# Late expert sums of the last two units: sharing the work between the scalar and vector engines, with the matmul order and warm-up matmuls rearranged

A Trainium2 kernel in raw Bass, reviewed for correctness before it was run.

## The reference

~~~python
import numpy as np
import jax
import jax.numpy as jnp
def _softmax(x, axis=-1):
    return jax.nn.softmax(x, axis=axis)
def _gelu(x):
    return jax.nn.gelu(x, approximate=True)
def _silu(x):
    return jax.nn.silu(x)
def _sigmoid(x):
    return jax.nn.sigmoid(x)
def _layernorm(x, axis=-1, eps=1e-05):
    m = jnp.mean(x, axis=axis, keepdims=True)
    v = jnp.var(x, axis=axis, keepdims=True)
    return (x - m) / jnp.sqrt(v + eps)
def _scatter_add(tgt, idx, src, axis=0):
    return tgt.at[idx].add(src)
def _segment_sum(src, seg, n):
    return jax.ops.segment_sum(src, seg, n)
kernel_name = 'mk_adaln_d1_jaxref_r8_660649'
def setup_inputs(seed: int=0):
    np.random.seed(seed)
    _w = jnp.asarray
    def _L0_attn_setup():
        import jax, jax.numpy as jnp
        import numpy as np
        B, L, C = (4, 128, 128)
        H = 8
        D = C // H
        MAX_SAMPLES = 32
        HALF_S = MAX_SAMPLES // 2
        S = 2 * HALF_S + 1
        K = 64
        MAX_FREQ = 16.0
        MIN_FREQ = 1.0
        def _silu(v):
            return v * jax.nn.sigmoid(v)
        key = jax.random.key(seed)
        ks = jax.random.split(key, 6)
        x = jax.random.normal(ks[0], (B, L, C), dtype=jnp.float32)
        wave_w = jax.random.normal(ks[1], (2 * H, C), dtype=jnp.float32) * 0.02
        wave_b = jnp.zeros((2 * H,), dtype=jnp.float32)
        kernel_w = jax.random.normal(ks[2], (H * K, C), dtype=jnp.float32) * (0.1 / np.sqrt(C))
        kernel_b = jnp.zeros((H * K,), dtype=jnp.float32)
        out_w = jax.random.normal(ks[3], (C, C), dtype=jnp.float32) * (0.1 / np.sqrt(C))
        return {'x': x, 'wave_w': wave_w, 'wave_b': wave_b, 'kernel_w': kernel_w, 'kernel_b': kernel_b, 'out_w': out_w}
    _L0_attn_in = _L0_attn_setup()
    def _L0_ffn_setup():
        import jax, jax.numpy as jnp
        import numpy as np
        TOP_K = 2
        key = jax.random.key(seed)
        ks = jax.random.split(key, 5)
        B, S, H, E = (2, 128, 128, 8)
        return {'hidden_states': jax.random.normal(ks[0], (B, S, H), dtype=jnp.float32), 'router_w': jax.random.normal(ks[1], (E, H), dtype=jnp.float32) * 0.02, 'router_b': jax.random.normal(ks[2], (E,), dtype=jnp.float32) * 0.02, 'expert_w': jax.random.normal(ks[3], (E, H, H), dtype=jnp.float32) * 0.02, 'expert_b': jax.random.normal(ks[4], (E, H), dtype=jnp.float32) * 0.02}
    _L0_ffn_in = _L0_ffn_setup()
    _L0_c = _w((lambda *s: np.random.randn(*s).astype(np.float32) * 0.05)(16, 128))
    _L0_wmod = _w((lambda *s: np.random.randn(*s).astype(np.float32) * 0.05)(128, 6 * 128) * 128 ** (-0.5))
    _d = {'L0_attn_x': _L0_attn_in['x'], 'L0_attn_wave_w': _L0_attn_in['wave_w'], 'L0_attn_wave_b': _L0_attn_in['wave_b'], 'L0_attn_kernel_w': _L0_attn_in['kernel_w'], 'L0_attn_kernel_b': _L0_attn_in['kernel_b'], 'L0_attn_out_w': _L0_attn_in['out_w'], 'L0_ffn_router_w': _L0_ffn_in['router_w'], 'L0_ffn_router_b': _L0_ffn_in['router_b'], 'L0_ffn_expert_w': _L0_ffn_in['expert_w'], 'L0_ffn_expert_b': _L0_ffn_in['expert_b'], 'L0_c': _L0_c, 'L0_wmod': _L0_wmod}
    _x0 = _d['L0_attn_x']
    _d['L0_attn_x'] = jax.random.normal(jax.random.fold_in(jax.random.key(seed), 1), (16, 256, 128), dtype=_x0.dtype)
    del _x0
    return _d
def reference(L0_attn_x, L0_attn_wave_w, L0_attn_wave_b, L0_attn_kernel_w, L0_attn_kernel_b, L0_attn_out_w, L0_ffn_router_w, L0_ffn_router_b, L0_ffn_expert_w, L0_ffn_expert_b, L0_c, L0_wmod):
    def _L0_attn_ref(x, wave_w, wave_b, kernel_w, kernel_b, out_w):
        import jax, jax.numpy as jnp
        import numpy as np
        B, L, C = (4, 128, 128)
        H = 8
        D = C // H
        MAX_SAMPLES = 32
        HALF_S = MAX_SAMPLES // 2
        S = 2 * HALF_S + 1
        K = 64
        MAX_FREQ = 16.0
        MIN_FREQ = 1.0
        def _silu(v):
            return v * jax.nn.sigmoid(v)
        Bb, Ll, Cc = x.shape
        wave = _silu(x @ wave_w.T + wave_b).reshape(Bb, Ll, 2, H)
        freq = jax.nn.sigmoid(wave[:, :, 0, :]) * (MAX_FREQ - MIN_FREQ) + MIN_FREQ
        phase = jnp.tanh(wave[:, :, 1, :]) * MAX_FREQ
        freq_avg = freq.mean(axis=-1)
        phase_avg = phase.mean(axis=-1)
        kernel = _silu(x @ kernel_w.T + kernel_b).reshape(Bb, Ll, H, K)
        w = kernel[:, :, :, :S]
        s_idx = jnp.arange(S, dtype=x.dtype) - HALF_S
        base = jnp.arange(Ll, dtype=x.dtype)
        pos = base[None, :, None] + s_idx[None, None, :] * freq_avg[:, :, None] + phase_avg[:, :, None]
        pos = jnp.clip(pos, 0.0, Ll - 1.0)
        lo = jnp.floor(pos).astype(jnp.int32)
        hi = jnp.minimum(lo + 1, Ll - 1)
        frac = pos - lo.astype(x.dtype)
        xh = x.reshape(Bb, Ll, H, D)
        b_ix = jnp.arange(Bb)[:, None, None]
        g_lo = xh[b_ix, lo]
        g_hi = xh[b_ix, hi]
        g = g_lo + frac[..., None, None] * (g_hi - g_lo)
        out_h = jnp.einsum('blshd,blhs->blhd', g, w)
        out = out_h.reshape(Bb, Ll, Cc)
        return _silu(out @ out_w.T)
    def _L0_ffn_ref(hidden_states, router_w, router_b, expert_w, expert_b):
        import jax, jax.numpy as jnp
        import numpy as np
        TOP_K = 2
        logits = jnp.einsum('bsh,eh->bse', hidden_states, router_w) + router_b
        routing_weights = jax.nn.softmax(logits, axis=-1)
        _, top_k_indices = jax.lax.top_k(routing_weights, TOP_K)
        E = router_w.shape[0]
        mask = jax.nn.one_hot(top_k_indices, E, dtype=hidden_states.dtype).sum(axis=-2)
        out = jnp.einsum('bse,ehd,bsd->bsh', mask, expert_w, hidden_states)
        out = out + jnp.einsum('bse,eh->bsh', mask, expert_b)
        return out
    x = L0_attn_x
    mod = (_silu(L0_c) @ L0_wmod).reshape(L0_c.shape[0], 6, 1, -1)
    sa, ca, ga, sb, cb, gb = (mod[:, 0], mod[:, 1], mod[:, 2], mod[:, 3], mod[:, 4], mod[:, 5])
    ga = (2 * (ga >= 0) - 1) * jnp.maximum(jnp.abs(ga), 0.25)
    gb = (2 * (gb >= 0) - 1) * jnp.maximum(jnp.abs(gb), 0.25)
    h = _layernorm(x, axis=-1) * (1 + ca) + sa
    x = x + ga * _L0_attn_ref(h, L0_attn_wave_w, L0_attn_wave_b, L0_attn_kernel_w, L0_attn_kernel_b, L0_attn_out_w)
    h = _layernorm(x, axis=-1) * (1 + cb) + sb
    x = x + gb * _L0_ffn_ref(h, L0_ffn_router_w, L0_ffn_router_b, L0_ffn_expert_w, L0_ffn_expert_b)
    return x
_drawn_inputs = setup_inputs
def setup_inputs(seed=0):
    import zlib
    import numpy as np
    out = dict(_drawn_inputs(seed))
    spreads = {'L0_attn_wave_b': (0.0, 0.8), 'L0_attn_kernel_b': (0.0, 0.8)}
    factors = {'L0_attn_wave_w': 8.0,
     'L0_attn_kernel_w': 8.0,
     'L0_attn_out_w': 8.0,
     'L0_ffn_router_b': 2.758,
     'L0_ffn_expert_b': 8.0}
    for name, (base, spread) in spreads.items():
        noise = np.random.default_rng([zlib.crc32(name.encode()), seed]).standard_normal(out[name].shape)
        drawn = base * np.exp(spread * noise) if base else spread * noise
        out[name] = jnp.asarray(drawn.astype(out[name].dtype))
    for name, factor in factors.items():
        out[name] = (out[name] * factor).astype(out[name].dtype)
    return out
~~~

## The kernel before

This version passed the check below.

Parts that the change does not touch are left out, as marked.

~~~python
from contextlib import ExitStack
import numpy as np
import concourse.bass as bass
from concourse import mybir
ALU = mybir.AluOpType
ACT = mybir.ActivationFunctionType
AX = mybir.AxisListType
F32 = mybir.dt.float32
BF16 = mybir.dt.bfloat16
I16 = mybir.dt.int16
P = 128
B, L, C = 16, 256, 128
LT = L // P
H, D = 8, 16
S, HALF = 33, 16
E = 8
EM = E - 1
EPS = 1e-5
NP = 3
NW = H * S
HG = 3
NG = -(-H // HG)
UNITS = ((0, 1),) + tuple((i, 2) for i in range(1, B - 1, 2)) + ((B - 1, 1),)
NU = len(UNITS)
BT = 2 * LT
BLK = 6
NB = -(-L // BLK)
SHIFT = 28
STAGES = ((5, 0, 9), (4, 12, 45), (3, 4, 50), (2, 0, 46), (1, 0, 44), (0, 0, 43))
NGRID = 50
WIDE = 64
ROWS = H + 1
RW = ROWS * S
MW = NB * BLK
OVER = MW - L
AW = MW + OVER
END, FAR = 19, 10
FREQ_MID, FREQ_T = 8.5, 7.5
PHASE = 16.0
ROUND = 12582912.0
def constants():
# ... lines 42 to 51 left out
    c["ends"] = np.broadcast_to(np.tile(ends, BT).reshape(1, -1), (P, BT * 2 * END)).astype(np.float32)
    p = np.arange(P, dtype=np.float32)
    c["lcol"] = np.stack([P + p if bt % LT else L - 1 - p for bt in range(BT)], axis=1)
    c["erow"] = np.broadcast_to(np.tile(np.arange(E, dtype=np.float32), NP), (P, NP * E)).copy()
# ... lines 56 to 59 left out
PACKS = {
# ... lines 61 to 68 left out
def build(nc, t):
    ctx = ExitStack()
    with ctx:
        def sb(name, shape, dt=F32):
            return ctx.enter_context(nc.sbuf_tensor(name, shape, dt))
        def bank(name):
            return ctx.enter_context(nc.psum_tensor(name, [P, 512], F32))
        def sem(name):
            return ctx.enter_context(nc.semaphore(name))
# ... lines 78 to 112 left out
        T = [sb(f"T{i}", [P, BT, ROWS, WIDE]) for i in range(2)]
# ... lines 114 to 122 left out
        AT = sb("AT", [P, BT, H, AW])
        A = [sb(f"A{i}", [P, LT, H, L]) for i in range(2)]
# ... lines 125 to 138 left out
        scratch = nc.dram_tensor("mask_rows", (2, EM, BT * P), BF16, kind="Internal").ap()
# ... lines 140 to 155 left out
        v_bs2 = sem("v_bs2"); v_mv2 = sem("v_mv2"); v_ve2 = sem("v_ve2")
        a_mu2 = sem("a_mu2"); a_sq2 = sem("a_sq2"); g_ve2 = sem("g_ve2"); g_rs2 = sem("g_rs2"); a_xn2 = sem("a_xn2")
        v_we = sem("v_we"); g_nm1 = sem("g_nm1"); g_nm2 = sem("g_nm2")
        t_xT = sem("t_xT"); a_hT = sem("a_hT"); t_hb = sem("t_hb"); a_hs = sem("a_hs")
        t_row = sem("t_row"); a_row = sem("a_row"); a_th = sem("a_th")
        v_sum = sem("v_sum"); v_f = sem("v_f"); v_fp = sem("v_fp"); v_inv = sem("v_inv"); v_lin = sem("v_lin"); a_u = sem("a_u"); a_uR = sem("a_uR")
        v_eI = sem("v_eI"); v_sc = sem("v_sc"); v_sf = sem("v_sf"); v_near = sem("v_near")
        v_mask = sem("v_mask"); v_lpe = sem("v_lpe"); v_fe = sem("v_fe"); v_pe = sem("v_pe"); v_kap = sem("v_kap")
        a_abs = sem("a_abs"); a_c = sem("a_c"); v_prod = sem("v_prod")
        v_net = sem("v_net"); v_mult = sem("v_mult"); v_end = sem("v_end"); v_endw = sem("v_endw")
        t_A = sem("t_A"); a_A = sem("a_A"); t_ao = sem("t_ao"); a_ao = sem("a_ao"); t_y = sem("t_y"); a_y = sem("a_y")
        a_g = sem("a_g"); t_g = sem("t_g"); v_x2 = sem("v_x2")
        t_x2T = sem("t_x2T"); a_h2T = sem("a_h2T"); t_lg = sem("t_lg"); v_lg = sem("v_lg")
        v_top = sem("v_top"); v_topi = sem("v_topi"); v_hit = sem("v_hit");
        t_mk = sem("t_mk"); a_mk = sem("a_mk"); t_mb = sem("t_mb"); v_hm = sem("v_hm")
        t_gb = sem("t_gb"); a_gb = sem("a_gb"); v_own = sem("v_own"); t_px = sem("t_px"); v_acc = sem("v_acc"); v_fin = sem("v_fin"); g_sum = sem("g_sum"); g_out = sem("g_out")
        t_moe = sem("t_moe"); a_moe = sem("a_moe"); t_out = sem("t_out"); v_out = sem("v_out")
        block = ctx.enter_context(nc.Block())
        N_ZERO = 5
        LAST = NU - 1
        LATE = NU - 2
        EARLY = 2
        def spread(ap, shape, axis):
            return ap.unsqueeze(axis).to_broadcast(shape)
        def run(i, lag, stage, *args):
            if 0 <= i + lag < NU:
                stage(i + lag, *args)
        def second(i, lag, stage, *args):
            if 0 <= i + lag < NU and UNITS[i + lag][1] == 2:
                stage(i + lag, *args)
        def before(n):
            return UNITS[n][0] if n < NU else B
        def tiles(n):
            return LT * UNITS[n][1]
        def of_x(n):
            return x[:, LT * before(n):LT * before(n) + tiles(n), :]
        def rows_of(name, n):
            i0, ni = UNITS[n]
            return t[name][i0:i0 + ni].rearrange("b (t p) c -> p (b t) c", p=P)
        def h2T_of(n):
            return h2L if n == LAST else h2T
        def mkT_of(n):
            return mkL if n == LAST else mkT
        def four_banks(k):
            return (pT[0], pT[1], pR[0], pR[1])[k % 4]
        LATE_TILES = [(n, bt) for n in (LATE, LAST) for bt in range(tiles(n))]
        NQ = len(LATE_TILES)
        def late_x(q):
            n, bt = LATE_TILES[q]
            return of_x(n)[:, bt, :]
        def late_gate(q):
            n, bt = LATE_TILES[q]
            return gbr[:, before(n) - before(LATE) + bt // LT, :]
        def scale_of(k, n, b):
            return modT[:, k, before(n) + b:before(n) + b + 1]
        def start_of(n, bt, rows):
            if bt % LT == 0:
                return T[n % 2][:, bt, rows, SHIFT + S - 1:SHIFT - 1:-1]
            return T[n % 2][:, bt, rows, SHIFT:SHIFT + S]
        def cells_of(bt):
            return AT[:, bt, :, MW - 1::-1] if bt % LT == 0 else AT[:, bt, :, OVER:AW]
        @block.sync
        def _(sp):
# ... lines 219 to 234 left out
            def masks(n):
# ... lines 236 to 239 left out
                if n >= 2:
                    sp.wait_ge(d_mkb[n % 2], 16 * (n // 2))
                sp.dma_start(scratch[n % 2][:, 0:w], mkT[0:EM, 0:w]).then_inc(d_mk, 16)
                sp.wait_ge(d_mk, 16 * (n + 1))
                if n >= 2:
                    sp.wait_ge(v_hm, before(n - 1))
                sp.dma_start(mkb[n % 2][:, :, 0:w], spread(scratch[n % 2][:, 0:w], [P, EM, w], 0)).then_inc(d_mkb[n % 2], 16)
            def store(n):
                if n < LATE:
                    sp.wait_ge(v_out, n + 1)
                else:
                    sp.wait_ge(g_out, NQ - 1 if n == LAST else tiles(LATE))
                    if n == LAST:
                        sp.wait_ge(v_fin, 3)
                sp.dma_start(rows_of("out", n), of_x(n)).then_inc(d_out, 16)
            for i in range(-2, NU + 2):
# ... lines 256 to 259 left out
        def _(pool):
# ... lines 261 to 263 left out
            for i in range(2):
                nc.gpsimd.memset(hs[i][:, :, :, :], 0.0).then_inc(g_zero, 1)
            pool.wait_ge(g_zero, 1)
            def variance(w, sq, ve, done, count):
                nc.gpsimd.tensor_scalar(ve[:, 0:w], sq[:, 0:w], 1.0 / C, EPS, ALU.mult, ALU.add).then_inc(done, 1)
                pool.wait_ge(done, count)
            def rstd(n, ve, rs, out, mu, nm, last):
                w = tiles(n)
                nc.gpsimd.tensor_tensor(rs[:, 0:w], ve[:, 0:w], mhalf[:, 0:w], ALU.pow).then_inc(out, 1)
                pool.wait_ge(out, n + 1)
                nc.gpsimd.tensor_tensor(nm[:, 0:w], mu[:, 0:w], rs[:, 0:w], ALU.mult).then_inc(last, 1)
            def rstd1(n):
                if n > 0:
                    pool.wait_ge(a_xn1, n)
                if n < EARLY:
                    pool.wait_ge(v_ve1, n + 1)
                else:
                    pool.wait_ge(a_sq1, n - EARLY + 1)
                    variance(tiles(n), sq1, ve1, g_ve1, n - EARLY + 1)
                rstd(n, ve1, rs1, g_rs1, mu1, nm1, g_nm1)
            def rstd2(n):
                if n > 0:
                    pool.wait_ge(a_xn2, n)
                if n < LATE:
                    pool.wait_ge(a_sq2, n + 1)
                    variance(tiles(n), sq2, ve2, g_ve2, n + 1)
                else:
                    pool.wait_ge(v_ve2, n - LATE + 1)
                rstd(n, ve2, rs2, g_rs2, mu2, nm2, g_nm2)
            for i in range(-2, NU + 2):
                run(i, -1, rstd2)
                run(i, 2, rstd1)
            for q in range(NQ - 1):
                pool.wait_ge(v_acc, E * (q + 1))
                if q == 0:
                    pool.wait_ge(a_gb, 1)
                nc.gpsimd.tensor_tensor(acc[:, q, 0, :], acc[:, q, 0, :], acc[:, q, 1, :], ALU.add).then_inc(g_sum, 1)
                pool.wait_ge(g_sum, 2 * q + 1)
                nc.gpsimd.tensor_tensor(acc[:, q, 0, :], acc[:, q, 0, :], late_gate(q), ALU.mult).then_inc(g_sum, 1)
                pool.wait_ge(g_sum, 2 * q + 2)
                nc.gpsimd.tensor_tensor(late_x(q), acc[:, q, 0, :], late_x(q), ALU.add).then_inc(g_out, 1)
        @block.scalar
        def _(act):
            act.dma_start(cT[:, :], t["cT"]).then_inc(d_c, 16)
            act.dma_start(wmod[:, 0:2 * C], t["wmod"][:, 0:2 * C]).then_inc(d_wmod[0], 16)
            act.dma_start(kbl[:, 0:NW + H], t["bias"][:, 0:NW + H].to_broadcast([NP, NW + H])).then_inc(d_kb, 16)
            act.dma_start(kbl[:, NW + H:NW + 2 * H], t["bias"][:, NW + 32:NW + 40].to_broadcast([NP, H])).then_inc(d_kb, 16)
            act.wait_ge(d_c, 16)
            nc.scalar.activation(scT[:, :], cT[:, :], ACT.Silu).then_inc(a_silc, 1)
            act.dma_start(wmod[:, 2 * C:6 * C], t["wmod"][:, 2 * C:6 * C]).then_inc(d_wmod[1], 16)
            def squares(n, junk, total, mu, meant, count, sq, done):
                w = tiles(n)
                nc.scalar.activation(mu[:, 0:w], total[:, 0:w], ACT.Copy, scale=-1.0 / C).then_inc(meant, 1)
                act.wait_ge(meant, count)
                for bt in range(w):
# ... lines 319 to 341 left out
            def clear(bt):
                nc.scalar.activation(T[1][:, bt, :, :], spread(warm[:, 0:WIDE], [P, ROWS, WIDE], 1), ACT.Copy).then_inc(a_zero, 1)
            def normal(n, ready, xn, rs, nm, done):
                act.wait_ge(ready, n + 1)
# ... lines 346 to 358 left out
            def front_hT(n):
# ... lines 360 to 365 left out
                for b in range(UNITS[n][1]):
                    nc.scalar.activation(hT[:, b * L:(b + 1) * L], pX[:, b * L:(b + 1) * L], ACT.Identity,
                                         bias=scale_of(0, n, b), scale=scale_of(1, n, b)).then_inc(a_hT, 1)
            def front_row(n, *own):
                for bt in (q for q in own if q < tiles(n)):
                    g = LT * before(n) + bt
# ... lines 372 to 380 left out
            def front_hs(n):
# ... lines 382 to 387 left out
                dst = hs[n % 2][:, 0:w, :, :].rearrange("p t (j a) (q d) -> p (t j) (a q) d", a=2, q=2)[:, :, 0:4:3, :]
                nc.scalar.activation(dst, pX[:, 0:w * C].rearrange("p (x a d) -> p x a d", a=2, d=D), ACT.Copy).then_inc(a_hs, 1)
            def front_wave(n):
                act.wait_ge(a_row, LT * before(n + 1))
# ... lines 392 to 400 left out
            def front_u(n):
# ... lines 402 to 409 left out
                if n > 0:
                    act.wait_ge(v_sc, n)
                nc.scalar.activation(uR[:, 0:tiles(n), :], u[:, 0:tiles(n), :], ACT.Copy, bias=ROUND).then_inc(a_uR, 1)
            def front_c(n, r0, r1):
                w = tiles(n)
# ... lines 415 to 421 left out
            def front_fall(n):
                w = tiles(n)
                act.wait_ge(a_abs, BLK * (n + 1))
                nc.scalar.activation(c[:, 0:w, :], c[:, 0:w, :], ACT.Relu, bias=1.0, scale=-1.0).then_inc(a_c, 1)
            def mid_A(n, b, halves=(0, 1)):
                img = before(n) + b
                if n > 0:
                    act.wait_ge(t_ao, before(n - 1) + min(b, UNITS[n - 1][1] - 1) + 1)
                for m in halves:
                    for j in range(H // 2):
                        k = 4 * m + j
                        act.wait_ge(t_A, 8 * img + k + 1)
                        nc.scalar.activation(A[b][:, m, 2 * j:2 * j + 2, :].rearrange("p h l -> p (h l)"), four_banks(k)[:, :],
                                             ACT.Copy).then_inc(a_A, 1)
            def mid_ao(n):
                w = tiles(n) * P
                act.wait_ge(t_ao, before(n + 1))
                if n > 0:
                    act.wait_ge(t_y, n)
                nc.scalar.activation(aoT[:, 0:w], pY[:, 0:w], ACT.Copy).then_inc(a_ao, 1)
            def mid_y(n):
                w = tiles(n) * P
# ... lines 444 to 447 left out
            def mid_gate(n):
# ... lines 449 to 451 left out
                for b in range(UNITS[n][1]):
                    nc.scalar.activation(y[:, b * L:(b + 1) * L], y[:, b * L:(b + 1) * L], ACT.Copy,
                                         scale=scale_of(2, n, b)).then_inc(a_g, 1)
            def back_h2T(n):
                act.wait_ge(t_x2T, n + 1)
# ... lines 457 to 461 left out
                for b in range(UNITS[n][1]):
                    nc.scalar.activation(h2T_of(n)[:, b * L:(b + 1) * L], pX[:, b * L:(b + 1) * L], ACT.Identity,
                                         bias=scale_of(3, n, b), scale=scale_of(4, n, b)).then_inc(a_h2T, 1)
            def back_mk(n):
                w = tiles(n) * P
                act.wait_ge(t_mk, n + 1)
                if 0 < n < LAST:
                    act.wait_ge(t_moe, before(n))
                    act.wait_ge(d_mk, 16 * n)
                nc.scalar.activation(mkT_of(n)[:, 0:w], pL[0:NP * E, 0:w], ACT.Copy).then_inc(a_mk, 1)
            def back_moe(n):
                if n > 0:
                    act.wait_ge(t_out, n)
                act.wait_ge(t_moe, before(n + 1))
                for b in range(UNITS[n][1]):
                    nc.scalar.activation(moeT[:, b * L:(b + 1) * L], pE[:, b * L:(b + 1) * L], ACT.Copy,
                                         scale=scale_of(5, n, b)).then_inc(a_moe, 1)
            def gate_rows():
                act.wait_ge(t_gb, 1)
                nc.scalar.activation(gbr[:, :, :].rearrange("p b c -> p (b c)"), pX[:, 0:3 * C], ACT.Copy).then_inc(a_gb, 1)
            for i in range(-2, LAST):
                second(i, -1, mid_A, 1)
# ... lines 484 to 500 left out
                if i == -1:
                    clear(3)
                    act.wait_ge(d_first, 16)
                    nc.scalar.activation(ident16[:, :], ident, ACT.Copy).then_inc(a_id, 1)
                run(i, -1, stats2)
                if i >= 0:
# ... lines 507 to 512 left out
                run(i, -1, back_h2T)
                run(i, 2, squares1)
                run(i, -2, back_moe)
                run(i, 0, mid_A, 0)
                run(i, -1, back_mk)
                run(i, 2, norm1)
                if i == -2:
                    act.wait_ge(v_zero, 1)
                    clear(0)
            mid_A(LATE, 1)
            front_c(LAST, 0, BLK)
            mid_ao(LATE)
            front_fall(LAST)
            mid_y(LATE)
            mid_gate(LATE)
            gate_rows()
            mid_A(LAST, 0)
            norm2(LATE)
            mid_ao(LAST)
            back_h2T(LATE)
            mid_y(LAST)
            mid_gate(LAST)
            back_mk(LATE)
            back_moe(LATE - 1)
            norm2(LAST)
            back_h2T(LAST)
            back_mk(LAST)
        @block.vector
        def _(dve):
            def parts_of(x_, rest, parts, done):
                nc.vector.tensor_copy(parts[:, 0, :], x_).then_inc(done, 1)
                dve.wait_ge(done, 1)
                nc.vector.tensor_tensor(rest, x_, parts[:, 0, :], ALU.subtract).then_inc(done, 1)
                dve.wait_ge(done, 2)
                nc.vector.tensor_copy(parts[:, 1, :], rest).then_inc(done, 1)
                dve.wait_ge(done, 3)
                nc.vector.tensor_tensor(parts[:, 2, :], rest, parts[:, 1, :], ALU.subtract).then_inc(done, 1)
            def on_partitions(parts, sums_, out, of_part, done):
                dve.wait_ge(done, 4)
                nc.vector.tensor_scalar(sums_[:, 0, :], parts[:, 0, :], of_part[:, 0:1], None, ALU.mult).then_inc(done, 1)
                dve.wait_ge(done, 5)
                nc.vector.scalar_tensor_tensor(sums_[:, 1, :], parts[:, 1, :], of_part[:, 1:2], sums_[:, 0, :],
                                               ALU.mult, ALU.add).then_inc(done, 1)
                dve.wait_ge(done, 6)
                nc.vector.scalar_tensor_tensor(out, parts[:, 2, :], of_part[:, 2:3], sums_[:, 1, :],
                                               ALU.mult, ALU.add).then_inc(done, 1)
            def start():
                nc.vector.memset(warm[:, :], 0.0).then_inc(v_zero, 1)
# ... lines 561 to 573 left out
            def expert_weights():
# ... lines 575 to 577 left out
                dve.wait_ge(v_we, 1)
                nc.vector.tensor_scalar(weT[:, EM, :], weT[:, EM, :], 2.0, None, ALU.mult).then_inc(v_we, 1)
            def modulation(part):
                ks = slice(0, 2) if part == 0 else slice(2, 6)
# ... lines 582 to 584 left out
                dve.wait_ge(v_modT, 2 * part + 1)
                nc.vector.tensor_scalar(modT[:, 3 * part + 1, :], modT[:, 3 * part + 1, :], 1.0, None, ALU.add).then_inc(v_modT, 1)
            def gates():
                gate = modT[:, 2:6:3, :]
                dve.wait_ge(v_modT, 3)
                nc.vector.tensor_scalar(gsT[:, :, :], gate, 0.0, 2.0, ALU.is_ge, ALU.mult)
                nc.vector.scalar_tensor_tensor(gaT[:, :, :], gate, -1.0, gate, ALU.mult, ALU.max).then_inc(v_gate, 1)
                dve.wait_ge(v_gate, 1)
                nc.vector.tensor_scalar(gaT[:, :, :], gaT[:, :, :], 0.25, None, ALU.max).then_inc(v_gate, 1)
                dve.wait_ge(v_gate, 2)
                nc.vector.scalar_tensor_tensor(gate, gsT[:, :, :], -1.0, gaT[:, :, :], ALU.add, ALU.mult).then_inc(v_gate, 1)
            def stats1(n):
                w = tiles(n)
# ... lines 598 to 608 left out
                nc.vector.tensor_scalar(mu1[:, 0:w], mv1[:, 0:w, 0], -1.0, None, ALU.mult)
                nc.vector.tensor_scalar(ve1[:, 0:w], mv1[:, 0:w, 1], EPS, None, ALU.add).then_inc(v_ve1, 1)
            def stats2(n):
                w = tiles(n)
# ... lines 613 to 622 left out
                nc.vector.tensor_scalar(mu2[:, 0:w], mv2[:, 0:w, 0], -1.0, None, ALU.mult)
                nc.vector.tensor_scalar(ve2[:, 0:w], mv2[:, 0:w, 1], EPS, None, ALU.add).then_inc(v_ve2, 1)
            def line(n):
                w = tiles(n)
                dve.wait_ge(a_th, n + 1)
                if n == 0:
                    dve.wait_ge(d_early, 16)
                nc.vector.tensor_reduce(sums[:, 0:w, :], th[:, 0:w, :, :], AX.X, ALU.add).then_inc(v_sum, 1)
                dve.wait_ge(v_sum, n + 1)
                nc.vector.tensor_scalar(f[:, 0:w], sums[:, 0:w, 0], FREQ_T / H, FREQ_MID, ALU.mult, ALU.add).then_inc(v_f, 1)
                nc.vector.scalar_tensor_tensor(lp[:, 0:w], sums[:, 0:w, 1], PHASE / H, lcol[:, 0:w], ALU.mult,
                                               ALU.add).then_inc(v_fp, 1)
                dve.wait_ge(v_f, n + 1)
                nc.vector.reciprocal(invf[:, 0:w], f[:, 0:w]).then_inc(v_inv, 1)
                dve.wait_ge(v_fp, n + 1)
                nc.vector.tensor_scalar(lpe[:, 0:w, 0], lp[:, 0:w], -1.0, 1.0, ALU.mult, ALU.add)
                nc.vector.tensor_scalar(lpe[:, 0:w, 1], lp[:, 0:w], 2.0 - L, None, ALU.add).then_inc(v_lpe, 1)
                dve.wait_ge(v_inv, n + 1)
                nc.vector.scalar_tensor_tensor(nlf[:, 0:w], lp[:, 0:w], -1.0, invf[:, 0:w], ALU.mult, ALU.mult).then_inc(v_lin, 1)
                nc.vector.tensor_tensor(fe[:, 0:w, :], spread(f[:, 0:w], [P, w, 2 * END], 2), ends[:, 0:w, :],
                                        ALU.mult).then_inc(v_fe, 1)
            def both(n):
                return fe[:, 0:tiles(n), :].rearrange("p a (e s) -> p a e s", e=2)
            def past_ends(n):
# ... lines 647 to 649 left out
                nc.vector.tensor_tensor(both(n), both(n),
                                        spread(lpe[:, 0:w, :], [P, w, 2, END], 3), ALU.add).then_inc(v_pe, 1)
            def ends_of(n):
                dve.wait_ge(v_pe, n + 1)
# ... lines 654 to 675 left out
            def cells_from(n):
# ... lines 677 to 680 left out
                nc.vector.tensor_tensor(near[:, 0:w, :], sf[:, 0:w, :], spread(f[:, 0:w], [P, w, NB], 2),
                                        ALU.mult).then_inc(v_near, 1)
            def network(n, stages):
                for k in stages:
# ... lines 685 to 695 left out
            def product(n, far):
# ... lines 697 to 701 left out
                nc.vector.tensor_tensor(prod[:, 0:w, :, :], T[n % 2][:, 0:w, 0:H, c0:c0 + count],
                                        spread(kap[:, 0:w, side, 0:count], [P, w, H, count], 2), ALU.mult).then_inc(v_prod, 1)
            def sum_ends(n, far):
                w = tiles(n)
# ... lines 706 to 710 left out
                src = prod[:, 0:w, :, :].rearrange("p (b t) h s -> p b t h s", t=LT)
                nc.vector.tensor_reduce(cells[:, :, own, :], src, AX.X, ALU.add).then_inc(v_endw, 1)
            def spread_out(n, bt):
                b = bt // LT
# ... lines 715 to 719 left out
                nc.vector.tensor_tensor(
                    cells_of(bt).rearrange("p h (j r) -> p h j r", r=BLK),
                    spread(T[n % 2][:, bt, 0:H, 0:NB], [P, H, NB, BLK], 3),
                    spread(c[:, bt, :].rearrange("p (j r) -> p j r", r=BLK), [P, H, NB, BLK], 1),
                    ALU.mult).then_inc(v_mult, 1)
            def set_ends(n, b):
                dve.wait_ge(v_mult, LT * (before(n) + b + 1))
# ... lines 727 to 741 left out
            def logits(n):
# ... lines 743 to 746 left out
                nc.vector.tensor_tensor(lg[:, 0:w, :], pL[:, 0:w * E].rearrange("p (a e) -> p a e", e=E),
                                        spread(rb[:, :], [P, w, E], 1), ALU.add).then_inc(v_lg, 1)
            def best(n):
                dve.wait_ge(v_lg, n + 1)
# ... lines 751 to 762 left out
            def masked(n, b):
                dve.wait_ge(a_h2T, before(n) + b + 1)
                if n > 0:
                    dve.wait_ge(t_moe, before(n - 1) + min(b, UNITS[n - 1][1] - 1) + 1)
                if b == 0:
                    dve.wait_ge(d_mkb[n % 2], 16 * (n // 2 + 1))
                nc.vector.tensor_tensor(hm[b][:, :, :], mkb[n % 2][:, :, b * L:(b + 1) * L],
                                        spread(h2T[:, b * L:(b + 1) * L], [P, EM, L], 1),
                                        ALU.mult).then_inc(v_hm, 1)
            def total(n):
                dve.wait_ge(t_out, n + 1)
                nc.vector.tensor_tensor(of_x(n), pE[:, 0:tiles(n) * C].rearrange("p (a c) -> p a c", c=C),
                                        of_x(n),
                                        ALU.add).then_inc(v_out, 1)
            def owners(n):
                w = tiles(n)
                dve.wait_ge(v_hit, n + 1)
                nc.vector.tensor_tensor(own_of(n), hit[:, 0:w, 0, 0:E], hit[:, 0:w, 1, 0:E], ALU.add).then_inc(v_own, 1)
            def own_of(n):
                return own[:, 0:tiles(n), :] if n == LATE else ownL[:, :, :]
            def late_sum(q):
                n, bt = LATE_TILES[q]
                dve.wait_ge(v_own, n - LATE + 1)
                for k in range(E):
                    if k % 4 == 0:
                        dve.wait_ge(t_px, 2 * q + k // 4 + 1)
                    src = four_banks(2 * q + k // 4)[:, (k % 4) * C:(k % 4 + 1) * C]
                    half = acc[:, q, k % 2, :]
                    if k < 2:
                        ins = nc.vector.tensor_scalar(half, src, own_of(n)[:, bt, k:k + 1], None, ALU.mult)
                    else:
                        dve.wait_ge(v_acc, E * q + k - 1)
                        ins = nc.vector.scalar_tensor_tensor(half, src, 1.0 if k == EM else own_of(n)[:, bt, k:k + 1], half,
                                                             ALU.mult, ALU.add)
                    ins.then_inc(v_acc, 1)
            def late_total(q):
                dve.wait_ge(v_acc, E * (q + 1))
                dve.wait_ge(a_gb, 1)
                nc.vector.tensor_tensor(acc[:, q, 0, :], acc[:, q, 0, :], acc[:, q, 1, :], ALU.add).then_inc(v_fin, 1)
                dve.wait_ge(v_fin, 1)
                nc.vector.tensor_tensor(acc[:, q, 0, :], acc[:, q, 0, :], late_gate(q), ALU.mult).then_inc(v_fin, 1)
                dve.wait_ge(v_fin, 2)
                nc.vector.tensor_tensor(late_x(q), acc[:, q, 0, :], late_x(q), ALU.add).then_inc(v_fin, 1)
            start()
            stats1(0)
            projection_parts()
            modulation(0)
            projection_rows()
            for i in range(-1, LAST):
                run(i, 0, network, range(0, 1))
                if i == -1:
                    stats1(1)
# ... lines 815 to 852 left out
            sum_ends(LAST, 1)
            network(LAST, range(2, 6))
            masked(LATE - 1, 0)
            spread_out(LAST, 0)
            spread_out(LAST, 1)
            set_ends(LAST, 0)
            residual(LATE)
            stats2(LATE)
            dve.wait_ge(g_rs2, LATE + 1)
            masked(LATE - 1, 1)
            route(LATE)
            owners(LATE)
            residual(LAST)
            stats2(LAST)
            late_sum(0)
            total(LATE - 1)
            late_sum(1)
            late_sum(2)
            route(LAST)
            owners(LAST)
            for q in range(3, NQ):
                late_sum(q)
            late_total(NQ - 1)
        @block.tensor
        def _(pe):
            mm = nc.tensor.matmul
            def warm_up(count, bank=pE):
                for _ in range(count):
                    mm(bank[:, :], warm[:, 0:P], warm[:, :], start=True, stop=True)
            pe.wait_ge(v_zero, 1)
            warm_up(9)
            pe.wait_ge(a_silc, 1)
# ... lines 885 to 892 left out
            def front_xT(n):
# ... lines 894 to 900 left out
                ins.then_inc(t_xT, 1)
            def front_row(n, *own):
                for bt in (q for q in own if q < tiles(n)):
                    g = LT * before(n) + bt
# ... lines 905 to 960 left out
            def mid_gate(n):
# ... lines 962 to 964 left out
                ins.then_inc(t_g, 1)
            def back_x2T(n):
                pe.wait_ge(a_xn2, n + 1)
                if n == LATE:
                    pe.wait_ge(a_gb, 1)
                pe.wait_ge(a_hs, min(n + 3, NU))
                if n > 0:
# ... lines 972 to 988 left out
                    pe.wait_ge(a_id, 1)
                for bt in range(tiles(n)):
                    for k in range(2):
                        ins = mm(pL[0:NP * E, bt * P:(bt + 1) * P], hit[:, bt, k, :], ident16[:, :],
                                 start=(k == 0), stop=(k == 1))
                ins.then_inc(t_mk, 1)
            def gate_rows():
                pe.wait_ge(a_h2T, before(LATE))
                for b in range(3):
                    ins = nc.tensor.transpose(pX[:, b * C:(b + 1) * C],
                                              modT[:, 5, before(LATE) + b:before(LATE) + b + 1].to_broadcast([P, P]), ident)
                ins.then_inc(t_gb, 1)
            def late_rows(q, half):
                n, bt = LATE_TILES[q]
                if q >= 2:
                    pe.wait_ge(v_acc, E * (q - 2) + 4 * half + 4)
                dst = four_banks(2 * q + half)
                rows = slice(bt * P, (bt + 1) * P)
                ins = mm(dst[:, :], h2T_of(n)[:, rows], weT[:, 4 * half:4 * half + 4, :].rearrange("p e c -> p (e c)"),
                         start=True, stop=(half == 0))
                if half == 1:
                    pe.wait_ge(a_mk, n + 1)
                    ins = mm(dst[:, 3 * C:4 * C], mkT_of(n)[:, rows], ebp[:, :], start=False, stop=True)
                ins.then_inc(t_px, 1)
            def back_experts(n, b, own=range(EM)):
                img = before(n) + b
                if own[0] == 0:
                    if b == 0:
                        back_plain(n)
                    pe.wait_ge(v_hm, img + 1)
                for e in own:
# ... lines 1020 to 1026 left out
                    pe.wait_ge(v_we, 2)
                if n > 0:
                    pe.wait_ge(v_out, n)
                pe.wait_ge(a_mk, n + 1)
                w = tiles(n) * P
                mm(pE[:, 0:w], weT[:, EM, :], h2T[:, 0:w], start=True, stop=False)
                mm(pE[:, 0:w], ebp[:, :], mkT[:, 0:w], start=False, stop=False)
            def back_out(n):
                pe.wait_ge(a_moe, before(n + 1))
                for bt in range(tiles(n)):
                    ins = nc.tensor.transpose(pE[:, bt * P:(bt + 1) * P], moeT[:, bt * P:(bt + 1) * P], ident)
                ins.then_inc(t_out, 1)
            for i in range(-2, LAST):
                second(i, -1, mid_A, 1, 0)
                run(i, 1, front_xT)
                second(i, -1, mid_A, 1, 1)
                second(i, -1, mid_attend, 1, 0)
                second(i, -1, mid_attend, 1, 1)
                run(i, 1, front_row, 0)
                run(i, -1, mid_y)
                run(i, 1, front_row, 1)
                run(i, -1, mid_gate)
                run(i, 1, front_row, 2, 3)
                if i == -1:
                    modulation(1, range(2, 6))
                run(i, 1, front_hb)
                if i == -1:
                    warm_up(18)
                run(i, -2, back_experts, 0)
                second(i, -2, back_experts, 1, range(0, 5))
                if i == 1:
                    warm_up(23)
                elif i == 2:
                    warm_up(12, pT[0])
                run(i, -1, back_x2T)
                second(i, -2, back_experts, 1, range(5, EM))
                if 0 < i < 3:
# ... lines 1064 to 1086 left out
            mid_A(LAST, 0, 0)
            mid_A(LAST, 0, 1)
            mid_attend(LAST, 0, 0)
            mid_attend(LAST, 0, 1)
            back_experts(LATE - 1, 1, range(0, 1))
            back_x2T(LATE)
            mid_y(LAST)
            back_experts(LATE - 1, 1, range(1, 3))
            back_logits(LATE)
            mid_gate(LAST)
            back_experts(LATE - 1, 1, range(3, 6))
            back_experts(LATE - 1, 1, range(6, EM))
            back_mk(LATE)
            late_rows(0, 0)
            late_rows(0, 1)
            back_out(LATE - 1)
            late_rows(1, 0)
            late_rows(1, 1)
            back_x2T(LAST)
            late_rows(2, 0)
            late_rows(2, 1)
            back_logits(LAST)
            late_rows(3, 0)
            back_mk(LAST)
            late_rows(3, 1)
            for q in range(4, NQ):
                late_rows(q, 0)
                late_rows(q, 1)
def kernel(L0_attn_x, L0_attn_wave_w, L0_attn_wave_b, L0_attn_kernel_w, L0_attn_kernel_b, L0_attn_out_w,
           L0_ffn_router_w, L0_ffn_router_b, L0_ffn_expert_w, L0_ffn_expert_b, L0_c, L0_wmod):
    import concourse.bacc as bacc
    from concourse.bass_utils import run_bass_kernel_spmd
    a = lambda x: np.ascontiguousarray(np.asarray(x))
    K = L0_attn_kernel_w.shape[0] // H
    arrays = constants()
    arrays["x"] = a(L0_attn_x)
    arrays["kwl"] = a(np.asarray(L0_attn_kernel_w).reshape(H, K, C)[:, :S].transpose(2, 0, 1)).reshape(C, NW)
    kb = np.zeros(NG * HG * S, np.float32)
    kb[:NW] = np.asarray(L0_attn_kernel_b).reshape(H, K)[:, :S].reshape(NW)
    arrays["kb"] = kb.reshape(NG, HG * S).T
    arrays["kbl"] = a(np.asarray(L0_attn_kernel_b).reshape(H, K)[:, :S].reshape(1, NW))
    arrays["wvT"], arrays["wvb"] = np.zeros((C, 40), np.float32), np.zeros((40, 1), np.float32)
    for r0, r1 in ((0, 0), (32, H)):
# ... lines 1130 to 1135 left out
    arrays["eb"] = a(np.tile(np.asarray(L0_ffn_expert_b), (NP, 1)))
# ... lines 1137 to 1142 left out
    for name, v in arrays.items():
        v = a(v)
        feed[f"in_{name}"] = v
        t[name] = nc.dram_tensor(f"in_{name}", v.shape, mybir.dt.from_np(v.dtype), kind="ExternalInput").ap()
    t["mod"] = nc.dram_tensor("mod_rows", (B, 6, C), F32, kind="Internal").ap()
    t["weights"] = nc.dram_tensor("weights", (NW, L), F32, kind="Internal").ap()
    t["out"] = nc.dram_tensor("out_0", (B, L, C), F32, kind="ExternalOutput").ap()
# ... lines 1150 to 1153 left out
~~~

## The change

The tail of the kernel sums eight expert outputs per tile for the six tiles of the last two units, and the vector engine used to do all eight steps. The change gives the first two products of each tile to the scalar engine (`late_first`), which writes them into the two halves of `acc`, and leaves six accumulating steps to the vector engine. A new semaphore `a_acc` hands the halves over, and the waits on `v_acc` are recounted with `ED = E - 2`. The tensor engine's tail is reordered to supply the banks earlier, and a few warm-up matmuls are added in trip `i == 1`.

~~~diff
--- before.py
+++ after.py
@@ -167,9 +167,9 @@
         a_g = sem("a_g"); t_g = sem("t_g"); v_x2 = sem("v_x2")
         t_x2T = sem("t_x2T"); a_h2T = sem("a_h2T"); t_lg = sem("t_lg"); v_lg = sem("v_lg")
         v_top = sem("v_top"); v_topi = sem("v_topi"); v_hit = sem("v_hit");
         t_mk = sem("t_mk"); a_mk = sem("a_mk"); t_mb = sem("t_mb"); v_hm = sem("v_hm")
-        t_gb = sem("t_gb"); a_gb = sem("a_gb"); v_own = sem("v_own"); t_px = sem("t_px"); v_acc = sem("v_acc"); v_fin = sem("v_fin"); g_sum = sem("g_sum"); g_out = sem("g_out")
+        t_gb = sem("t_gb"); a_gb = sem("a_gb"); v_own = sem("v_own"); t_px = sem("t_px"); a_acc = sem("a_acc"); v_acc = sem("v_acc"); v_fin = sem("v_fin"); g_sum = sem("g_sum"); g_out = sem("g_out")
         t_moe = sem("t_moe"); a_moe = sem("a_moe"); t_out = sem("t_out"); v_out = sem("v_out")
         block = ctx.enter_context(nc.Block())
         N_ZERO = 5
         LAST = NU - 1
@@ -199,8 +199,11 @@
         def four_banks(k):
             return (pT[0], pT[1], pR[0], pR[1])[k % 4]
         LATE_TILES = [(n, bt) for n in (LATE, LAST) for bt in range(tiles(n))]
         NQ = len(LATE_TILES)
+        ED = E - 2
+        def own_of(n):
+            return own[:, 0:tiles(n), :] if n == LATE else ownL[:, :, :]
         def late_x(q):
             n, bt = LATE_TILES[q]
             return of_x(n)[:, bt, :]
         def late_gate(q):
@@ -293,9 +296,9 @@
             for i in range(-2, NU + 2):
                 run(i, -1, rstd2)
                 run(i, 2, rstd1)
             for q in range(NQ - 1):
-                pool.wait_ge(v_acc, E * (q + 1))
+                pool.wait_ge(v_acc, ED * (q + 1))
                 if q == 0:
                     pool.wait_ge(a_gb, 1)
                 nc.gpsimd.tensor_tensor(acc[:, q, 0, :], acc[:, q, 0, :], acc[:, q, 1, :], ALU.add).then_inc(g_sum, 1)
                 pool.wait_ge(g_sum, 2 * q + 1)
@@ -524,20 +527,33 @@
             mid_ao(LATE)
             front_fall(LAST)
             mid_y(LATE)
             mid_gate(LATE)
+            def late_first(q):
+                n, bt = LATE_TILES[q]
+                act.wait_ge(v_own, n - LATE + 1)
+                act.wait_ge(t_px, 2 * q + 1)
+                for k in range(2):
+                    nc.scalar.activation(acc[:, q, k, :], four_banks(2 * q)[:, k * C:(k + 1) * C], ACT.Copy,
+                                         scale=own_of(n)[:, bt, k:k + 1]).then_inc(a_acc, 1)
             gate_rows()
             mid_A(LAST, 0)
             norm2(LATE)
             mid_ao(LAST)
             back_h2T(LATE)
             mid_y(LAST)
             mid_gate(LAST)
             back_mk(LATE)
+            late_first(0)
             back_moe(LATE - 1)
             norm2(LAST)
+            late_first(1)
             back_h2T(LAST)
+            late_first(2)
+            late_first(3)
             back_mk(LAST)
+            late_first(4)
+            late_first(5)
         @block.vector
         def _(dve):
             def parts_of(x_, rest, parts, done):
                 nc.vector.tensor_copy(parts[:, 0, :], x_).then_inc(done, 1)
@@ -777,27 +793,24 @@
             def owners(n):
                 w = tiles(n)
                 dve.wait_ge(v_hit, n + 1)
                 nc.vector.tensor_tensor(own_of(n), hit[:, 0:w, 0, 0:E], hit[:, 0:w, 1, 0:E], ALU.add).then_inc(v_own, 1)
-            def own_of(n):
-                return own[:, 0:tiles(n), :] if n == LATE else ownL[:, :, :]
             def late_sum(q):
                 n, bt = LATE_TILES[q]
                 dve.wait_ge(v_own, n - LATE + 1)
-                for k in range(E):
-                    if k % 4 == 0:
+                for k in range(2, E):
+                    if k in (2, 4):
                         dve.wait_ge(t_px, 2 * q + k // 4 + 1)
-                    src = four_banks(2 * q + k // 4)[:, (k % 4) * C:(k % 4 + 1) * C]
                     half = acc[:, q, k % 2, :]
-                    if k < 2:
-                        ins = nc.vector.tensor_scalar(half, src, own_of(n)[:, bt, k:k + 1], None, ALU.mult)
+                    if k < 4:
+                        dve.wait_ge(a_acc, 2 * q + k - 1)
                     else:
-                        dve.wait_ge(v_acc, E * q + k - 1)
-                        ins = nc.vector.scalar_tensor_tensor(half, src, 1.0 if k == EM else own_of(n)[:, bt, k:k + 1], half,
-                                                             ALU.mult, ALU.add)
-                    ins.then_inc(v_acc, 1)
+                        dve.wait_ge(v_acc, ED * q + k - 3)
+                    nc.vector.scalar_tensor_tensor(half, four_banks(2 * q + k // 4)[:, (k % 4) * C:(k % 4 + 1) * C],
+                                                   1.0 if k == EM else own_of(n)[:, bt, k:k + 1], half,
+                                                   ALU.mult, ALU.add).then_inc(v_acc, 1)
             def late_total(q):
-                dve.wait_ge(v_acc, E * (q + 1))
+                dve.wait_ge(v_acc, ED * (q + 1))
                 dve.wait_ge(a_gb, 1)
                 nc.vector.tensor_tensor(acc[:, q, 0, :], acc[:, q, 0, :], acc[:, q, 1, :], ALU.add).then_inc(v_fin, 1)
                 dve.wait_ge(v_fin, 1)
                 nc.vector.tensor_tensor(acc[:, q, 0, :], acc[:, q, 0, :], late_gate(q), ALU.mult).then_inc(v_fin, 1)
@@ -864,10 +877,10 @@
             owners(LATE)
             residual(LAST)
             stats2(LAST)
             late_sum(0)
+            late_sum(1)
             total(LATE - 1)
-            late_sum(1)
             late_sum(2)
             route(LAST)
             owners(LAST)
             for q in range(3, NQ):
@@ -1000,9 +1013,11 @@
                 ins.then_inc(t_gb, 1)
             def late_rows(q, half):
                 n, bt = LATE_TILES[q]
                 if q >= 2:
-                    pe.wait_ge(v_acc, E * (q - 2) + 4 * half + 4)
+                    if half == 0:
+                        pe.wait_ge(a_acc, 2 * (q - 2) + 2)
+                    pe.wait_ge(v_acc, ED * (q - 2) + 4 * half + 2)
                 dst = four_banks(2 * q + half)
                 rows = slice(bt * P, (bt + 1) * P)
                 ins = mm(dst[:, :], h2T_of(n)[:, rows], weT[:, 4 * half:4 * half + 4, :].rearrange("p e c -> p (e c)"),
                          start=True, stop=(half == 0))
@@ -1038,14 +1053,20 @@
                 ins.then_inc(t_out, 1)
             for i in range(-2, LAST):
                 second(i, -1, mid_A, 1, 0)
                 run(i, 1, front_xT)
+                if i == 1:
+                    warm_up(2)
                 second(i, -1, mid_A, 1, 1)
                 second(i, -1, mid_attend, 1, 0)
                 second(i, -1, mid_attend, 1, 1)
                 run(i, 1, front_row, 0)
+                if i == 1:
+                    warm_up(2)
                 run(i, -1, mid_y)
                 run(i, 1, front_row, 1)
+                if i == 1:
+                    warm_up(1)
                 run(i, -1, mid_gate)
                 run(i, 1, front_row, 2, 3)
                 if i == -1:
                     modulation(1, range(2, 6))
@@ -1098,21 +1119,22 @@
             back_experts(LATE - 1, 1, range(6, EM))
             back_mk(LATE)
             late_rows(0, 0)
             late_rows(0, 1)
+            late_rows(1, 0)
             back_out(LATE - 1)
-            late_rows(1, 0)
+            back_x2T(LAST)
             late_rows(1, 1)
-            back_x2T(LAST)
             late_rows(2, 0)
             late_rows(2, 1)
             back_logits(LAST)
             late_rows(3, 0)
+            late_rows(3, 1)
+            late_rows(4, 0)
             back_mk(LAST)
-            late_rows(3, 1)
-            for q in range(4, NQ):
-                late_rows(q, 0)
-                late_rows(q, 1)
+            late_rows(4, 1)
+            late_rows(5, 0)
+            late_rows(5, 1)
 def kernel(L0_attn_x, L0_attn_wave_w, L0_attn_wave_b, L0_attn_kernel_w, L0_attn_kernel_b, L0_attn_out_w,
            L0_ffn_router_w, L0_ffn_router_b, L0_ffn_expert_w, L0_ffn_expert_b, L0_c, L0_wmod):
     import concourse.bacc as bacc
     from concourse.bass_utils import run_bass_kernel_spmd
~~~

## The check

The check is the build for the chip, then a run in the instruction-level simulator with its race detector on. The run must end, and the outputs must be finite and agree with the reference within bounds. The ways it can end:

A. it passes
B. a data race: two accesses to the same memory (SBUF, PSUM or DRAM) that nothing orders, a PSUM bank conflict among them
C. a semaphore race: a wait that different increments can meet, or an increment or clear that is not ordered with a wait and can change what the wait sees
D. deadlock or hang: instructions wait on each other for ever, whether the build finds the cycle, the simulator stops, or the run times out
E. NaN or inf turns up in an output or on the way
F. wrong values: finite, but they differ from the reference by more than the check allows
G. a read of memory that was never written or still holds another tile's data, or an access out of bounds
H. the build refuses the kernel: no space, an operand or instruction that the hardware rules do not allow, or a check of the builder such as low-precision accumulation
I. the chip stops the program with an error

## The review, before the run

The unit table gives `NU` = 9, `LATE` = 7 with four tiles and `LAST` = 8 with two. So `q` runs 0..5 and `ED` is 6. Even `q` uses banks `pT[0]`, `pT[1]`, and odd `q` uses `pR[0]`, `pR[1]`.

**ScalarE and VectorE on one PSUM bank (least trusted).**
- `late_first(q)` reads columns 0..127 and then 128..255 of `four_banks(2 * q)`.
- `late_sum(q)` reads columns 256..383 (k=2) and 384..511 (k=3) of the same bank.
- The only order between them is `dve.wait_ge(a_acc, 2 * q + k - 1)`. For k=2 this is `2q+1`, which the first activation alone meets.
- The second activation (k=1) therefore has no order with the vector read for k=2. Both cover all 128 partitions of one 2 KiB bank.
- The wait covers the data dependency through `acc[:, q, 0, :]`, but not the bank.
- The Trainium skill's PSUM page says that two engines on one bank and quadrant collide even when both only read and their columns differ.
- For k=3 the wait is `2q+2`, which is safe. Waiting for `2q+2` at k=2 as well would close the gap.
- Before the change one engine made all these reads. In the other visible places where both engines read a bank (`pE`, `pL`), a PE step stands between them.
- The open question is whether the detector counts two reads as a bank conflict.

**Bank reuse by PE.** `late_rows(q, 0)` waits `a_acc >= 2(q-2)+2` and `v_acc >= 6(q-2)+2`, so all four readers of the bank are done. `late_rows(q, 1)` waits `v_acc >= 6(q-2)+6`, and only VectorE reads that bank. For q = 0 and 1 the last readers are `mid_A(LAST, 0)`, whose copies `mid_attend(LAST, ...)` must consume first. Moving `late_rows(1, 0)` above `back_out` loses nothing.

**Counts.**
- `v_acc` is 6q+1..6q+6 for k=2..7. The wait `ED * q + k - 3` names the step two earlier on the same half.
- Pool waits `6(q+1)` and `late_total(5)` waits 36, which is the final value.
- `a_acc` ends at 12, raised by ScalarE alone in order.
- `t_px` is still raised in the order `2q+half+1`.

**Deadlock.**
- `late_first(0)` needs `owners(LATE)` and `late_rows(0, 0)`. Neither waits on later ScalarE work.
- `back_out(LATE - 1)` needs `back_moe`, which follows `late_first(0)`.
- `back_x2T(LAST)` needs `norm2(LAST)`. Its statistics come from `stats2(LAST)`, ahead of `late_sum(0)`.
- `late_rows(1, 1)` follows, so `late_sum(1)` can finish before `total(LATE - 1)`.
- `late_rows(4, 0)` needs `late_first(2)` and k=3 of `late_sum(2)`. Both come before anything that waits on `back_mk(LAST)`.
- `late_rows(4, 1)` needs `a_mk` = 9. ScalarE reaches that after `late_first(3)`, whose bank `late_rows(3, 0)` is already issued.
- `late_rows(5, 0)` needs `a_acc` 8 and `v_acc` 20. Both are reachable, so there is no cycle.

**SBUF.** `acc` is indexed by `q`, so no slot is reused. ScalarE reads `own` after `v_own`. Pool's reads of `acc` follow ScalarE's writes through VectorE's waits. `h2L` is ready before `late_rows(4, 0)`, because `back_logits(LAST)` goes first.

**Warm-ups.** The five new matmuls write `pE` at `i == 1`. Expert work starts with `n = 0` at `i == 2`, and `warm_up(23)` already wrote `pE` later in the same trip. They appear safe.

**Operands and numerics.** `ACT.Copy` from PSUM with a per-partition `scale` already appears in `back_moe`. The dtype of `own` is declared out of view and is probably the default F32. The products and their order of addition are unchanged. `own_of` moved to the enclosing scope, where both engine blocks see it.

A 38%, B 54%, C 2%, D 2%, E 0%, F 1%, G 1%, H 2%, I 0%.

Forecast: B.

## The result

The version failed with a data race.

~~~text
PsumBankConflict: PSUM bank conflict (core 0): DVE READ(pT0) and the earlier Activation READ(pT0) both use PSUM bank 0, partitions 0-31, and nothing orders them: the earlier instruction is Activation instruction #561 and engine DVE is only synchronized with Activation instructions through #560. Two engines may not access one 2048-byte PSUM bank within the same 32-partition quadrant at the same time, reads included and whether or not their bytes overlap (here partitions 0-127 on Activation and 0-127 on DVE): the bank is one single-ported RAM per partition and the hardware does not arbitrate. On trn2 the NEFF runs to completion and NRT reports TRAINIUM_NC_ERROR_TYPE_PSUM_COLLISION (NRT_EXEC_COMPLETED_WITH_ERR, code 1004), a colliding read can return corrupted data and a colliding Activation or DVE write is mostly dropped; measured for every pairing of a PE write, an Activation read or write and a DVE read or write in one block, clean across quadrants and across banks. Order the two with a semaphore wait, or put them on different banks. (neuron-cc's scheduler fences such pairs, in a pass concourse does not run; Tile serializes the accesses to each PSUM bank.)
Prior Instruction I-1344 : ACT Activation out=[dt.float32@acc_set+128:[[1536, 128], [1, 128]]] in=[dt.float32@pT0_set+128:[[512, 128], [1, 128]], 0, dt.float32@own_set+1:[[32, 128], [1, 1]], 0] func=ActivationFunctionType.Copy  update:S[a_acc]++1
Current Instruction I-2299 : DVE TensorScalarPtr wait:S[a_acc]>=1 out=[dt.float32@acc_set:[[1536, 128], [1, 128]]] in=[dt.float32@pT0_set+256:[[512, 128], [1, 128]], dt.float32@own_set+2:[[32, 128], [1, 1]], dt.float32@acc_set:[[1536, 128], [1, 128]]] op0=AluOpType.mult reverse0=False op1=AluOpType.add reverse1=False apply_transpose=False is_tensor_scalar_addr=False is_scalar_tensor_tensor=True is_tensor_tensor_scan=False negate_second_output=False  update:S[v_acc]++1
~~~

## The repair

A later version passed the same check. Against the failing version:

~~~diff
--- before.py
+++ after.py
@@ -795,21 +795,21 @@
                 dve.wait_ge(v_hit, n + 1)
                 nc.vector.tensor_tensor(own_of(n), hit[:, 0:w, 0, 0:E], hit[:, 0:w, 1, 0:E], ALU.add).then_inc(v_own, 1)
             def late_sum(q):
                 n, bt = LATE_TILES[q]
                 dve.wait_ge(v_own, n - LATE + 1)
                 for k in range(2, E):
                     if k in (2, 4):
                         dve.wait_ge(t_px, 2 * q + k // 4 + 1)
                     half = acc[:, q, k % 2, :]
-                    if k < 4:
-                        dve.wait_ge(a_acc, 2 * q + k - 1)
-                    else:
+                    if k == 2:
+                        dve.wait_ge(a_acc, 2 * q + 2)
+                    elif k >= 4:
                         dve.wait_ge(v_acc, ED * q + k - 3)
                     nc.vector.scalar_tensor_tensor(half, four_banks(2 * q + k // 4)[:, (k % 4) * C:(k % 4 + 1) * C],
                                                    1.0 if k == EM else own_of(n)[:, bt, k:k + 1], half,
                                                    ALU.mult, ALU.add).then_inc(v_acc, 1)
             def late_total(q):
                 dve.wait_ge(v_acc, ED * (q + 1))
                 dve.wait_ge(a_gb, 1)
                 nc.vector.tensor_tensor(acc[:, q, 0, :], acc[:, q, 0, :], acc[:, q, 1, :], ALU.add).then_inc(v_fin, 1)
                 dve.wait_ge(v_fin, 1)
~~~

## Why

**The fault.** `late_first(q)` on ScalarE issues two activations, for k=0 and k=1. Both read `four_banks(2 * q)`, at `k * C:(k + 1) * C`, and each raises `a_acc` by one. `late_sum(q)` on VectorE reads columns 2C to 4C of the same bank for k=2 and k=3. What orders it behind ScalarE is

`dve.wait_ge(a_acc, 2 * q + k - 1)`

At k=2 this asks for `2q+1`. ScalarE had raised `a_acc` to `2q` by the end of the previous tile, so the first activation alone meets the wait. That is enough for the data: k=2 accumulates into `acc[:, q, 0, :]`, which the k=0 activation wrote. It says nothing about the k=1 activation, which is still free to read the bank.

**The message, worked out.**
- The ScalarE instruction writes `acc_set+128` and reads `pT0_set+128` with scale `own_set+1`. Offset 128 in `acc` is q=0, second half, so this is k=1 of `late_first(0)`.
- The vector instruction reads `pT0_set+256` with `own_set+2` and writes `acc_set` at offset 0. This is k=2 of `late_sum(0)`. Its wait is printed as `S[a_acc]>=1`, which is 2·0+2−1.
- VectorE is synchronized with ScalarE "only" through #560, and the k=1 read is #561. With the wait at 1, #560 must be the k=0 activation.
- Both reads cover partitions 0-127 of one bank. Their columns differ (128-255 against 256-383), but the rule goes by bank and quadrant, reads included.

Before the change VectorE made all eight reads itself, so no second engine read the bank during the sum.

**The repair.** The line `dve.wait_ge(a_acc, 2 * q + 2)` at `k == 2` removes the fault. The value `2q+2` is reached only when both activations of the tile have completed, so ScalarE is off the bank before the first vector read.

At k=3 the wait is dropped. It asked for the same `2q+2`, which VectorE's queue has by then already passed, and the half that k=1 wrote is covered by the same wait. `elif k >= 4` keeps the old `v_acc` waits; it only follows from the new branch.

This is a cure: a real order is added between the two engines. The other side of the bank's reuse was already closed and is untouched. From q=2 on, `late_rows(q, 0)` waits on both `a_acc` and `v_acc` for tile q−2 before PE overwrites the bank, and `late_first` waits on `t_px` after that.

The reordered matmuls, the moved `own_of`, the `ED` counts and the added warm-ups do not differ between the failing and the passing version. They have nothing to do with this fault.

**What is not settled.** The run names only q=0. In the visible code the same gap stands at every q, since no other wait puts `late_sum(q)` at k=2 behind the second activation; the other tiles were not run to a report. The cost in time of waiting for one more activation per tile is not shown either.

## On a chip

It could do harm on a chip: the Trainium skill's PSUM page reports that overlapping ScalarE and VectorE reads of one bank and quadrant raised `PSUM_COLLISION` (status 1004) in every execute tried, disjoint columns included, and that colliding readers mostly get wrong data. The k=1 activation directly follows the k=0 activation whose completion releases the vector read, so the two reads can overlap if VectorE is already waiting there; this kernel's timing on a chip was not run.

## The review in hindsight

The review was right, in cause and in letter. The deciding step was to test the wait against the bank and not only against `acc`: "For k=2 this is `2q+1`, which the first activation alone meets." It then saw that the second activation shares the bank with the k=2 read, and it named the value `2q+2` at k=2, which is the repair.

The flaw is in the weighing. It left as "open" whether "the detector counts two reads as a bank conflict" and kept 38% on a pass. The PSUM page it had just cited counts reads against reads, and the stated check includes a race detector. With no line of code ordering the two reads, the doubt deserved less room.

## What to carry to other kernels

When part of a chain moves to another engine, check every wait twice: once for the tile it hands over, and once for the PSUM bank both engines then read. A count that releases the consumer after the first of several producer steps can be right for the data and still leave the later steps on the same bank unordered. Reads by two engines at disjoint columns of one bank and quadrant still conflict if nothing orders them, so check that waits order each engine's accesses to the bank against the other's, before and after, or use different banks.
